# A change to a kernel

A Trainium2 kernel in Tile for eight cores. Each change is traced through the code before it is run; then its result is given, and at the end why.

## The inputs

From the reference program:

~~~python
kernel_name = 'mk_adaln_d1_jaxref_r8_e23f24'
_drawn_inputs = setup_float32
def setup_float32(seed: int=0):
    np.random.seed(seed)
    _w = jnp.asarray
    def _L0_attn_setup():
        import jax, jax.numpy as jnp
        import numpy as np
        HIDDEN = 128
        B, S = (8, 256)
        key = jax.random.key(0)
        k_in, k_w, k_b = jax.random.split(key, 3)
        inputs = jax.random.normal(k_in, (B, S, HIDDEN), dtype=jnp.float32)
        Wq = jax.random.normal(k_w, (HIDDEN, HIDDEN), dtype=jnp.float32) / np.sqrt(HIDDEN)
        bq = jax.random.normal(k_b, (HIDDEN,), dtype=jnp.float32) * 0.01
        return {'inputs': inputs, 'Wq': Wq, 'bq': bq}
    _L0_attn_in = _L0_attn_setup()
    def _L0_ffn_setup():
        import jax, jax.numpy as jnp
        import numpy as np
        B, S, H, FFN, E = (2, 256, 128, 512, 8)
        key = jax.random.key(0)
        k0, k1, k2, k3 = jax.random.split(key, 4)
        return {'hidden_states': jax.random.normal(k0, (B, S, H), dtype=jnp.float32), 'Wr': jax.random.normal(k1, (H, E), dtype=jnp.float32) * 0.02, 'br': jnp.zeros((E,), dtype=jnp.float32), 'W1': jax.random.normal(k2, (E, H, FFN), dtype=jnp.float32) * 0.02, 'W2': jax.random.normal(k3, (E, FFN, H), dtype=jnp.float32) * 0.02}
    _L0_ffn_in = _L0_ffn_setup()
    _L0_c = _w((lambda *s: np.random.randn(*s).astype(np.float32) * 0.05)(16, 128))
    _L0_wmod = _w((lambda *s: np.random.randn(*s).astype(np.float32) * 0.05)(128, 6 * 128) * 128 ** (-0.5))
    _d = {'L0_attn_inputs': _L0_attn_in['inputs'], 'L0_attn_Wq': _L0_attn_in['Wq'], 'L0_attn_bq': _L0_attn_in['bq'], 'L0_ffn_Wr': _L0_ffn_in['Wr'], 'L0_ffn_br': _L0_ffn_in['br'], 'L0_ffn_W1': _L0_ffn_in['W1'], 'L0_ffn_W2': _L0_ffn_in['W2'], 'L0_c': _L0_c, 'L0_wmod': _L0_wmod}
    _x0 = _d['L0_attn_inputs']
    _d['L0_attn_inputs'] = jax.random.normal(jax.random.fold_in(jax.random.key(0), 1), (16, 512, 128), dtype=_x0.dtype)
    del _x0
    return _d
def setup_float32(seed=0):
    import zlib
    import numpy as np
    out = dict(_drawn_inputs(seed))
    spreads = {'L0_ffn_br': (0.0, 0.8)}
    factors = {'L0_attn_bq': 8.0, 'L0_ffn_Wr': 8.0, 'L0_ffn_W1': 7.475, 'L0_ffn_W2': 7.415}
    for name, (base, spread) in spreads.items():
        noise = np.random.default_rng([zlib.crc32(name.encode()), seed]).standard_normal(out[name].shape)
        drawn = base * np.exp(spread * noise) if base else spread * noise
        out[name] = jnp.asarray(drawn.astype(out[name].dtype))
    for name, factor in factors.items():
        out[name] = (out[name] * factor).astype(out[name].dtype)
    return out
def setup_inputs():
    return {k: jnp.asarray(v).astype(jnp.bfloat16) for k, v in setup_float32(0).items()}
~~~

## The kernel

This version passes the check below.

~~~python
from concourse import mybir, bass
from concourse.bass import RemoteDMATransfer, Dst
from concourse.libnrt import get_dma_mask_from_physical, logical_to_physical_core_id, PhysicalAddress
BF=mybir.dt.bfloat16; F32=mybir.dt.float32; F16=mybir.dt.float16; I32=mybir.dt.int32
A=mybir.ActivationFunctionType; ALU=mybir.AluOpType; AX=mybir.AxisListType
ET=mybir.EngineType
NW = 15
NS = NW * 64
def input_shard_spec():
    return {"L0_attn_inputs": (("core_a", "core_b", "hbm"), None, None), "L0_c": (("core_a", "core_b", "hbm"), None)}
def kernel(tc, ins, outs):
    nc = tc.nc
    V, S, T, G = nc.vector, nc.scalar, nc.tensor, nc.gpsimd
    x, c, wmod = ins["L0_attn_inputs"], ins["L0_c"], ins["L0_wmod"]
    Wq, bq, Wr, br = ins["L0_attn_Wq"], ins["L0_attn_bq"], ins["L0_ffn_Wr"], ins["L0_ffn_br"]
    W1, W2 = ins["L0_ffn_W1"], ins["L0_ffn_W2"]
    with tc.sbuf_pool(name="const", bufs=1) as cp, tc.sbuf_pool(name="work", bufs=2) as wp, \
            tc.psum_pool(name="pbig", bufs=3) as pb, tc.psum_pool(name="psm", bufs=2) as ps:
        xa = cp.tile([128, 2, 4, 128], BF, name="xa")
        nc.sync.dma_start(out=xa[:], in_=x[:, :, :].flatten().rearrange("(b p j h) -> p b j h", b=2, p=128, h=128))
        rows = cp.tile([3, 128], BF, name="rows")
        nc.scalar.dma_start(out=rows[0:2, :], in_=c[:, :])
        nc.scalar.dma_start(out=rows[2:3, :], in_=bq[:].rearrange("(a h) -> a h", a=1))
        wm = cp.tile([128, 768], BF, name="wm")
        nc.scalar.dma_start(out=wm[:], in_=wmod[:, :])
        wq = cp.tile([128, 128], BF, name="wq")
        nc.sync.dma_start(out=wq[:], in_=Wq[:, :])
        wr = cp.tile([128, 8], BF, name="wr")
        nc.sync.dma_start(out=wr[:], in_=Wr[:, :])
        brt = cp.tile([1, 8], BF, name="brt")
        nc.sync.dma_start(out=brt[:], in_=br[:].rearrange("(a h) -> a h", a=1))
        w1 = cp.tile([128, 8, 512], BF, name="w1")
        nc.sync.dma_start(out=w1[:], in_=W1[:, :, :].rearrange("e h f -> h e f"))
        w2 = cp.tile([128, 8, 512], BF, name="w2")
        nc.sync.dma_start(out=w2[:], in_=W2[:, :, :].rearrange("e (p c) h -> p e (c h)", p=128))
        mine = cp.tile([128, 2, 512], BF, name="mine")
        gath = cp.tile([128, 2, 8, 512], BF, name="gath")
        ov = outs[0][:].flatten().rearrange("(r b p f) -> p r b f", r=8, b=2, p=128)
        onesb = cp.tile([128, 512], BF, name="onesb")
        V.memset(onesb[:], 1.0)
        onesf = cp.tile([128, 128], F32, name="onesf")
        V.memset(onesf[:], 1.0)
        idb = cp.tile([128, 128], BF, name="idb")
        G.affine_select(out=idb[:], in_=onesb[:, 0:128], pattern=[[1, 128]], compare_op=ALU.is_equal, fill=0.0, base=0, channel_multiplier=-1)
        ub = cp.tile([128, 128], BF, name="ub")
        G.affine_select(out=ub[:], in_=onesb[:, 0:128], pattern=[[1, 128]], compare_op=ALU.is_gt, fill=0.0, base=0, channel_multiplier=-1)
        o64 = cp.tile([128, 128], BF, name="o64")
        G.memset(o64[:], 1.0 / 64)
        id16 = cp.tile([128, 128], F16, name="id16")
        G.tensor_copy(id16[:], idb[:])
        iof = cp.tile([128, NS], F16, name="iof")
        G.iota(iof[:], pattern=[[1, NS]], base=0, channel_multiplier=0, allow_small_or_imprecise_dtypes=True)
        slc = cp.tile([128, 8], F32, name="slc")
        G.iota(slc[:], pattern=[[128, 8]], base=0, channel_multiplier=1, allow_small_or_imprecise_dtypes=True)
        eo = cp.tile([1, 4, 8], BF, name="eo")
        G.iota(eo[:], pattern=[[0, 4], [64, 8]], base=0, channel_multiplier=0, allow_small_or_imprecise_dtypes=True)
        eo2 = cp.tile([128, 8], F32, name="eo2")
        G.iota(eo2[:], pattern=[[-64, 8]], base=448, channel_multiplier=0, allow_small_or_imprecise_dtypes=True)
        mi = cp.tile([1, 7, 8], F32, name="mi")
        G.iota(mi[:], pattern=[[1, 7], [0, 8]], base=0, channel_multiplier=0, allow_small_or_imprecise_dtypes=True)
        cm = cp.tile([1, 8], BF, name="cm")
        V.memset(cm[:], -65.0 / 128)
        rst = cp.tile([128, 4, 8], F32, name="rst")
        V.memset(rst[:], 1.0)
        V.memset(rst[:, :, 0:1], 0.0)
        addc = cp.tile([128, 6, 2], F32, name="addc")
        V.memset(addc[:], 0.0)
        V.memset(addc[:, 1:5:3, :], 1.0)
        nov = [cp.tile([128, 9], I32, name=f"nov{b}") for b in range(2)]
        vx = [cp.tile([128, 4, 147], BF, name=f"vx{b}") for b in range(2)]
        for b in range(2):
            G.memset(nov[b][:, 0:1], 0)
            G.memset(vx[b][:, :, 137:138], 1.0)
        cT = cp.tile([128, 4], F32, name="cT")
        wqT = cp.tile([128, 128], F32, name="wqT")
        th = cp.tile([128, 2], F32, name="th")
        sil = cp.tile([128, 4], BF, name="sil")
        sf = cp.tile([128, 2], F32, name="sf")
        mod = cp.tile([128, 6, 2], F32, name="mod")
        sg = cp.tile([128, 2, 2], F32, name="sg")
        gg = cp.tile([128, 2, 2], F32, name="gg")
        nm1 = cp.tile([128, 8], F32, name="nm1")
        v1 = cp.tile([128, 8], F32, name="v1")
        rs1 = cp.tile([128, 8], F32, name="rs1")
        n1 = cp.tile([128, 8, 128], BF, name="n1")
        st = cp.tile([128, 8, 6], F32, name="st")
        mv = cp.tile([128, 8, 2], F32, name="mv")
        dga = cp.tile([128, 2, 128], BF, name="dga")
        xT = [cp.tile([128, 512], BF, name=f"xT{b}") for b in range(2)]
        gs = mod[:, 2:6:3, :]
        bqc = cT[:, 2:3]
        M = lambda i, b: mod[:, i, b:b + 1]
        MB = lambda i, n: mod[:, i, :].rearrange("p (b o) -> p b o", o=1).to_broadcast([128, 2, n])
        def rsqrt(v, y, n):
            t = wp.tile([128, 8], I32, name="rt")
            q = wp.tile([128, 8], F32, name="rq")
            yield V.tensor_single_scalar(out=t[:, 0:n], in_=v.bitcast(I32), scalar=1, op=ALU.logical_shift_right)
            yield V.tensor_scalar(out=y.bitcast(I32), in0=t[:, 0:n], scalar1=-1, scalar2=0x5f3759df, op0=ALU.mult, op1=ALU.add)
            for _ in range(2):
                yield V.tensor_tensor(out=q[:, 0:n], in0=y, in1=y, op=ALU.mult)
                yield V.scalar_tensor_tensor(out=q[:, 0:n], in0=q[:, 0:n], scalar=-0.5, in1=v, op0=ALU.mult, op1=ALU.mult)
                yield V.scalar_tensor_tensor(out=y, in0=q[:, 0:n], scalar=1.5, in1=y, op0=ALU.add, op1=ALU.mult)
        warm = pb.tile([128, 2, 512], F32, name="big")
        def heat(n):
            for _ in range(n):
                T.matmul(warm[:, 0, :], onesb[:, 0:128], onesb[:], start=True, stop=True)
        with tc.manual_schedule(engines={ET.DVE, ET.PE, ET.Activation}):
            heat(6)
            ptr = ps.tile([128, 512], BF, name="sm")
            T.transpose(ptr[:, 0:3], rows[:], idb[0:3, 0:3])
            px = ps.tile([128, 512], BF, name="sm")
            for j in range(4):
                T.transpose(px[:, j * 128:(j + 1) * 128], xa[:, 0, j, :], idb[:])
            T.transpose(ptr[:, 128:256], wq[:], idb[:])
            heat(3)
            def ln_stats(b):
                for k in range(4):
                    yield V.bn_stats(out=st[:, b * 4 + k, :], in_=xa[:, b, k, :])
                for k in range(4):
                    yield V.bn_aggr(out=mv[:, b * 4 + k, :], in_=st[:, b * 4 + k, :])
                sl = slice(b * 4, b * 4 + 4)
                yield V.tensor_scalar(out=v1[:, sl], in0=mv[:, sl, 1], scalar1=1e-5, scalar2=None, op0=ALU.add)
                yield V.tensor_scalar(out=nm1[:, sl], in0=mv[:, sl, 0], scalar1=-1.0, scalar2=None, op0=ALU.mult)
            def ln_apply(b):
                for k in range(b * 4, b * 4 + 4):
                    yield V.tensor_scalar(out=n1[:, k, :], in0=xa[:, b, k % 4, :], scalar1=nm1[:, k:k + 1], scalar2=rs1[:, k:k + 1], op0=ALU.add, op1=ALU.mult)
            for _ in ln_stats(0):
                pass
            V.tensor_copy(cT[:, 0:3], ptr[:, 0:3])
            S.activation(th[:], cT[:, 0:2], A.Tanh, scale=0.5)
            S.copy(xT[0][:], px[:])
            S.copy(wqT[:], ptr[:, 128:256])
            r0 = rsqrt(v1[:, 0:4], rs1[:, 0:4], 4)
            s1_ = ln_stats(1)
            next(r0); next(s1_); next(r0)
            V.scalar_tensor_tensor(out=sil[:, 0:2], in0=th[:], scalar=1.0, in1=cT[:, 0:2], op0=ALU.add, op1=ALU.mult)
            V.scalar_tensor_tensor(out=sf[:], in0=th[:], scalar=1.0, in1=cT[:, 0:2], op0=ALU.add, op1=ALU.mult)
            next(r0)
            V.tensor_tensor(out=sil[:, 2:4], in0=sf[:], in1=sil[:, 0:2], op=ALU.subtract)
            pm = ps.tile([128, 512], F32, name="sm")
            for i in (0, 1, 2, 5, 4, 3):
                for k in range(2):
                    T.matmul(pm[:, i * 2:i * 2 + 2], wm[:, i * 128:(i + 1) * 128], sil[:, k * 2:k * 2 + 2], start=(k == 0), stop=(k == 1))
            heat(2)
            next(s1_); next(r0); next(s1_); next(r0); next(s1_); next(r0)
            V.scalar_tensor_tensor(out=mod[:], in0=pm[:, 0:12].rearrange("p (a b) -> p a b", b=2), scalar=0.5, in1=addc[:], op0=ALU.mult, op1=ALU.add)
            next(r0)
            V.scalar_tensor_tensor(out=gg[:], in0=gs, scalar=-1.0, in1=gs, op0=ALU.mult, op1=ALU.max)
            V.tensor_scalar(out=sg[:], in0=gs, scalar1=0.0, scalar2=2.0, op0=ALU.is_ge, op1=ALU.mult)
            next(r0, None)
            V.tensor_scalar(out=gg[:], in0=gg[:], scalar1=0.25, scalar2=None, op0=ALU.max)
            for _ in ln_apply(0):
                pass
            V.scalar_tensor_tensor(out=gs, in0=sg[:], scalar=-1.0, in1=gg[:], op0=ALU.add, op1=ALU.mult)
            for _ in s1_:
                pass
            for b in range(2):
                V.tensor_scalar(out=dga[:, b, :], in0=idb[:], scalar1=M(2, b), scalar2=None, op0=ALU.mult)
        r1 = rsqrt(v1[:, 4:8], rs1[:, 4:8], 4)
        for _ in r1:
            pass
        R = cp.tile([128, 2, 18], F32, name="R")
        sums = cp.tile([128, 2, 35], F32, name="sums")
        gaw = cp.tile([128, 2, 9], F32, name="gaw")
        Rh = cp.tile([128, 2, 2, 18], BF, name="Rh")
        gbb = cp.tile([128, 2], BF, name="gbb")
        rb = cp.tile([128, 2, 35], F32, name="rb")
        gbr = cp.tile([128, 2, 128], F32, name="gbr")
        G.memset(R[:, :, 8:9], 1.0)
        def router_consts():
            wrb = wr[:].rearrange("p (o e) -> p o e", o=1).to_broadcast([128, 2, 8])
            V.tensor_tensor(out=R[:, :, 0:8], in0=wrb, in1=MB(4, 8), op=ALU.mult)
            V.tensor_tensor(out=gaw[:], in0=R[:, :, 0:9], in1=MB(2, 9), op=ALU.mult)
            V.tensor_tensor(out=sums[:, :, 27:35], in0=wrb, in1=MB(3, 8), op=ALU.mult)
            V.tensor_tensor(out=sums[0:1, :, 27:35], in0=sums[0:1, :, 27:35], in1=brt[:].rearrange("p (o e) -> p o e", o=1).to_broadcast([1, 2, 8]), op=ALU.add)
            V.tensor_scalar(out=sums[:, :, 0:8], in0=R[:, :, 0:8], scalar1=-1.0 / 128, scalar2=None, op0=ALU.mult)
            V.tensor_copy(gbb[:], mod[:, 5, :])
            pg = ps.tile([128, 512], F32, name="sm")
            T.matmul(pg[:, 0:18], wqT[:], gaw[:].rearrange("p b e -> p (b e)"), start=True, stop=True)
            gpre = pg[:, 0:18].rearrange("p (b e) -> p b e", b=2)
            V.tensor_tensor(out=R[:, :, 9:18], in0=gpre, in1=MB(1, 9), op=ALU.mult)
            V.tensor_tensor(out=sums[:, :, 18:27], in0=gpre, in1=MB(0, 9), op=ALU.mult)
            V.tensor_copy(Rh[:, 0], R[:])
            V.scalar_tensor_tensor(out=sums[:, :, 18:27], in0=gaw[:], scalar=bqc, in1=sums[:, :, 18:27], op0=ALU.mult, op1=ALU.add)
            V.tensor_copy(sums[:, :, 8:18], R[:, :, 8:18])
            V.tensor_tensor(out=Rh[:, 1], in0=R[:], in1=Rh[:, 0], op=ALU.subtract)
            T.matmul(pg[:, 64:134], onesf[:], sums[:].rearrange("p b e -> p (b e)"), start=True, stop=True)
            for b in range(2):
                T.matmul(pg[:, 256 + b * 128:384 + b * 128], gbb[:, b:b + 1].to_broadcast([128, 128]), idb[:], start=True, stop=True)
            V.tensor_copy(rb[:].rearrange("p b e -> p (b e)"), pg[:, 64:134])
            S.copy(gbr[:].rearrange("p a h -> p (a h)"), pg[:, 256:512])
        RB = lambda b, lo, hi: rb[:, b, lo:hi].rearrange("p (o e) -> p o e", o=1).to_broadcast([128, 4, hi - lo])
        CB = lambda ap, n: ap.rearrange("p (j o) -> p j o", o=1).to_broadcast([128, 4, n])
        fl = lambda t: t[:].rearrange("p j e -> p (j e)")
        scale = 128 ** -0.5
        w1v = w1[:].rearrange("p e (f c) -> p e c f", c=4)
        w2v = w2[:].rearrange("p e (c h) -> p e c h", c=4)
        def send(cc, b, h, nh):
            w = 512 // nh
            sl = slice(h * w, h * w + w)
            sem = cc.sems[b + h]
            for arm in tc.SwitchCoreId([ET.Pool, ET.SP], n=512):
                rank = arm.logical % 8
                base = arm.logical - rank
                def ph(r): return logical_to_physical_core_id((base + r) % 128, arm.node_id_4, trn_type="TRN2")
                p0 = ph(0)
                dpa = PhysicalAddress.from_phys(p0)
                mask = get_dma_mask_from_physical(arm.pa.phys, p0)
                cc.remote_dma_fused([RemoteDMATransfer(dma_engine_mask=mask, src=mine[:, b, sl], dsts=[Dst(gath[:, b, rank, sl], rid=dpa.rid, pnc=dpa.pnc, write_sem=sem.sem)])])
                if rank == 0:
                    tot = sum(bin(get_dma_mask_from_physical(ph(r), p0)).count("1") for r in range(8))
                    cc.wait_inc(sem, tot, acquire=[gath[:, b, :, sl]])
                    nc.sync.dma_start(out=ov[:, :, b, sl], in_=gath[:, b, :, sl])
        def batch(b, cc):
            if b == 1:
                px = ps.tile([128, 512], BF, name="sm")
                for j in range(4):
                    T.transpose(px[:, j * 128:(j + 1) * 128], xa[:, b, j, :], idb[:])
                S.copy(xT[b][:], px[:])
                for _ in ln_apply(b):
                    pass
            pt = ps.tile([128, 512], BF, name="sm")
            for j in range(4):
                T.transpose(pt[:, j * 128:(j + 1) * 128], n1[:, b * 4 + j, :], idb[:])
            hT = wp.tile([128, 512], BF, name="hT")
            S.activation(hT[:], pt[:], A.Identity, scale=M(1, b), bias=M(0, b))
            pq = ps.tile([128, 512], F32, name="sm")
            T.matmul(pq[:], wq[:], hT[:], start=True, stop=True)
            QT = wp.tile([128, 512], BF, name="QT")
            S.activation(QT[:], pq[:], A.Identity, bias=bqc)
            sT = [pb.tile([128, 2, 512], F32, name="big") for _ in range(2)]
            mx = wp.tile([128, 4], BF, name="mx")
            for j in range(4):
                T.matmul(sT[j // 2][:, j % 2, :], QT[:, j * 128:(j + 1) * 128], QT[:], start=True, stop=True)
            pv = ps.tile([128, 512], F32, name="sm")
            for j in range(4):
                T.matmul(pv[:, j * 128:(j + 1) * 128], QT[:, j * 128:(j + 1) * 128], dga[:, b, :], start=True, stop=True)
            S.copy(vx[b][:, :, 0:128], pv[:].rearrange("p (j h) -> p j h", j=4))
            for h in range(2):
                V.tensor_reduce(out=mx[:, h * 2:h * 2 + 2], in_=sT[h][:], op=ALU.max, axis=AX.X, negate=True)
            yield
            pr = ps.tile([128, 512], F32, name="sm")
            prv = pr[:, 0:72].rearrange("p (j e) -> p j e", j=4)
            for j in range(4):
                for k in range(2):
                    T.matmul(prv[:, j, :], xT[b][:, j * 128:(j + 1) * 128], Rh[:, k, b, :], start=(k == 0), stop=(k == 1))
            Lk = wp.tile([128, 4, 9], F32, name="Lk")
            V.tensor_tensor(out=Lk[:], in0=prv[:, :, 0:9], in1=RB(b, 18, 27), op=ALU.add)
            vw = wp.tile([128, 4, 9], F32, name="vw")
            V.tensor_tensor(out=vw[:], in0=RB(b, 9, 18), in1=CB(nm1[:, b * 4:b * 4 + 4], 9), op=ALU.mult)
            V.tensor_tensor(out=vw[:], in0=prv[:, :, 9:18], in1=vw[:], op=ALU.add)
            V.tensor_tensor(out=vw[:], in0=vw[:], in1=CB(rs1[:, b * 4:b * 4 + 4], 9), op=ALU.mult)
            V.tensor_copy(vx[b][:, :, 128:137], vw[:])
            V.tensor_tensor(out=vx[b][:, :, 138:147], in0=vw[:], in1=vx[b][:, :, 128:137], op=ALU.subtract)
            for j in range(4):
                for q in range(4):
                    T.matmul(sT[j // 2][:, j % 2, q * 128:(q + 1) * 128], mx[:, q:q + 1].to_broadcast([128, 128]), idb[:], start=False, stop=True, skip_group_check=True)
            PT = wp.tile([128, 4, 512], BF, name="PT")
            for h in range(2):
                S.activation(PT[:, 2 * h:2 * h + 2, :], sT[h][:], A.Exp, scale=scale)
            po = pb.tile([128, 2, 512], F32, name="big")
            pov = po[:].rearrange("p a (c n) -> p (a c) n", c=2)
            for j in range(4):
                for k in range(4):
                    T.matmul(pov[:, j, 0:147], PT[:, k, j * 128:(j + 1) * 128], vx[b][:, k, :], start=(k == 0), stop=(k == 3))
            if b == 1:
                gd = wp.tile([128, 1], F32, name="gd")
                S.activation(gd[:], PT[:, 3, 0:1], A.Gelu)
            yield
            dn = wp.tile([128, 4], F32, name="dn")
            V.reciprocal(out=dn[:], in_=pov[:, :, 137])
            ah = wp.tile([128, 4, 9], F32, name="ah")
            V.tensor_copy(ah[:], pov[:, :, 138:147])
            x2 = wp.tile([128, 4, 128], BF, name="x2")
            st2 = wp.tile([128, 4, 6], F32, name="st2")
            mv2 = wp.tile([128, 4, 2], F32, name="mv2")
            for j in range(4):
                V.scalar_tensor_tensor(out=x2[:, j, :], in0=pov[:, j, 0:128], scalar=dn[:, j:j + 1], in1=xa[:, b, j, :], op0=ALU.mult, op1=ALU.add)
            lg = wp.tile([128, 4, 9], F32, name="lg")
            V.tensor_tensor(out=lg[:], in0=ah[:], in1=pov[:, :, 128:137], op=ALU.add)
            for j in range(4):
                V.bn_stats(out=st2[:, j, :], in_=x2[:, j, :])
            V.tensor_tensor(out=lg[:], in0=lg[:], in1=CB(dn[:], 9), op=ALU.mult)
            for j in range(4):
                V.bn_aggr(out=mv2[:, j, :], in_=st2[:, j, :])
            v2 = wp.tile([128, 4], F32, name="v2")
            rs2 = wp.tile([128, 4], F32, name="rs2")
            V.tensor_scalar(out=v2[:], in0=mv2[:, :, 1], scalar1=1e-5, scalar2=None, op0=ALU.add)
            rr = rsqrt(v2[:], rs2[:], 4)
            next(rr)
            V.tensor_tensor(out=lg[:], in0=lg[:], in1=Lk[:], op=ALU.add)
            next(rr)
            u9 = wp.tile([128, 4, 8], F32, name="u9")
            V.tensor_tensor(out=u9[:], in0=RB(b, 0, 8), in1=lg[:, :, 8:9].to_broadcast([128, 4, 8]), op=ALU.mult)
            next(rr)
            l8 = wp.tile([128, 4, 8], F32, name="l8")
            V.tensor_tensor(out=l8[:], in0=lg[:, :, 0:8], in1=u9[:], op=ALU.add)
            for _ in rr:
                pass
            V.tensor_tensor(out=l8[:], in0=l8[:], in1=CB(rs2[:], 8), op=ALU.mult)
            V.tensor_tensor(out=l8[:], in0=l8[:], in1=RB(b, 27, 35), op=ALU.add)
            lm = wp.tile([128, 4], F32, name="lm")
            V.tensor_reduce(out=lm[:], in_=l8[:], op=ALU.max, axis=AX.X)
            eq = wp.tile([128, 4, 8], F32, name="eq")
            inc = wp.tile([128, 4, 8], F32, name="inc")
            mk = wp.tile([128, 4, 8], BF, name="mk")
            V.tensor_tensor(out=eq[:], in0=l8[:], in1=CB(lm[:], 8), op=ALU.is_equal)
            V.tensor_tensor_scan(out=fl(inc), data0=fl(rst), data1=fl(eq), initial=0.0, op0=ALU.mult, op1=ALU.add)
            V.scalar_tensor_tensor(out=mk[:], in0=inc[:], scalar=1.0, in1=eq[:], op0=ALU.is_equal, op1=ALU.mult)
            mp = wp.tile([128, 4], F32, name="mp")
            S.activation(mp[:], lm[:], A.Tanh, scale=0.5)
            yield
            pk = ps.tile([128, 512], F32, name="sm")
            for j in range(4):
                T.matmul(pk[:, 64:72], o64[:], mk[:, j, :], start=(j == 0), stop=False)
            T.matmul(pk[:, 64:72], onesb[0:1, 0:128], cm[:], start=False, stop=True)
            for o in (0, 32):
                pkv = pk[:, o:o + 32].rearrange("p (j e) -> p j e", j=4)
                T.matmul(pk[:, o:o + 32], ub[:], fl(mk), start=True, stop=False)
                for j in range(3):
                    T.matmul(pkv[:, j + 1:4, :], onesb[:, 0:128], mk[:, j:j + 1, :].to_broadcast([128, 3 - j, 8]), start=False, stop=(j == 2 and o == 0))
                if o:
                    T.matmul(pkv, onesb[0:1, 0:128], eo[:], start=False, stop=True)
            pk0 = pk[:, 0:32].rearrange("p (j e) -> p j e", j=4)
            pk1 = pk[:, 32:64].rearrange("p (j e) -> p j e", j=4)
            V.tensor_scalar(out=nov[b][:, 1:9], in0=pk[:, 64:72], scalar1=-0.49, scalar2=None, op0=ALU.max)
            oi = wp.tile([128, 9], F32, name="oi")
            V.tensor_tensor_scan(out=oi[:], data0=onesf[:, 0:9], data1=nov[b][:], initial=0.0, op0=ALU.mult, op1=ALU.add)
            cE = wp.tile([128, 8], F32, name="cE")
            V.scalar_tensor_tensor(out=cE[:], in0=oi[:, 0:8], scalar=64.0, in1=eo2[:], op0=ALU.mult, op1=ALU.add)
            ec = wp.tile([1, 7, 8], F32, name="ec")
            V.tensor_tensor(out=ec[:], in0=oi[0:1, 1:9].rearrange("p (o e) -> p o e", o=1).to_broadcast([1, 7, 8]), in1=mi[:], op=ALU.is_le)
            dd = wp.tile([128, 4, 8], F32, name="dd")
            V.scalar_tensor_tensor(out=dd[:], in0=pk0, scalar=64.0, in1=cE[:].rearrange("p (o e) -> p o e", o=1).to_broadcast([128, 4, 8]), op0=ALU.is_ge, op1=ALU.mult)
            es = wp.tile([1, 7], F32, name="es")
            V.tensor_reduce(out=es[:], in_=ec[:], op=ALU.add, axis=AX.X)
            V.tensor_tensor(out=dd[:], in0=dd[:], in1=pk1, op=ALU.add)
            ei = wp.tile([1, 7], I32, name="ei")
            V.tensor_scalar(out=ei[:], in0=es[:], scalar1=7.0, scalar2=None, op0=ALU.min)
            V.tensor_tensor(out=dd[:], in0=dd[:], in1=mk[:], op=ALU.mult)
            de = wp.tile([128, 4], F32, name="de")
            n2 = wp.tile([128, 4, 128], BF, name="n2")
            V.tensor_scalar(out=n2[:, 0, :], in0=x2[:, 0, :], scalar1=mv2[:, 0, 0:1], scalar2=rs2[:, 0:1], op0=ALU.subtract, op1=ALU.mult)
            V.tensor_reduce(out=de[:], in_=dd[:], op=ALU.add, axis=AX.X)
            for j in range(1, 4):
                V.tensor_scalar(out=n2[:, j, :], in0=x2[:, j, :], scalar1=mv2[:, j, 0:1], scalar2=rs2[:, j:j + 1], op0=ALU.subtract, op1=ALU.mult)
            _, ev = nc.values_load_multi_w_load_instructions(ei[0:1, 0:7], engines=[ET.SP], min_val=0, max_val=7, skip_runtime_bounds_check_because="clamped on device")
            s1 = wp.tile([128, 7, 512], BF, name="s1")
            s2 = wp.tile([128, 7, 512], BF, name="s2")
            for m in range(7):
                nc.sync.dma_start(out=s1[:, m, :], in_=W1[bass.ds(ev[m], 1), :, :].rearrange("e h f -> h (e f)"))
                nc.sync.dma_start(out=s2[:, m, :], in_=W2[bass.ds(ev[m], 1), :, :].rearrange("e (p c) h -> p (e c h)", p=128))
            d16 = wp.tile([128, 4], F16, name="d16")
            pe = wp.tile([128, 4, NS], BF, name="pe")
            for j in range(4):
                V.tensor_scalar(out=pe[:, j, :], in0=iof[:], scalar1=de[:, j:j + 1], scalar2=None, op0=ALU.is_equal)
            V.tensor_copy(d16[:], de[:])
            V.tensor_scalar(out=mp[:], in0=mp[:], scalar1=0.5, scalar2=0.5, op0=ALU.mult, op1=ALU.add)
            pX = pb.tile([128, 2, 512], F32, name="big")
            xs = wp.tile([128, NS], BF, name="xs")
            for h, w in ((0, 512), (1, NS - 512)):
                for j in range(4):
                    T.matmul(pX[:, h, 0:w], n2[:, j, :], pe[:, j, h * 512:h * 512 + w], start=(j == 0), stop=(j == 3))
                S.activation(xs[:, h * 512:h * 512 + w], pX[:, h, 0:w], A.Identity, scale=M(4, b), bias=M(3, b))
            pd = ps.tile([128, 512], F32, name="sm")
            for j in range(4):
                T.matmul(pd[:, j * 128:(j + 1) * 128], d16[:, j:j + 1].to_broadcast([128, 128]), id16[:], start=True, stop=True)
            dr = wp.tile([128, 512], F16, name="dr")
            S.copy(dr[:], pd[:])
            yield
            q = wp.tile([128, 8, 512], BF, name="q")
            for w in range(8):
                V.tensor_scalar(out=q[:, w, :], in0=dr[:], scalar1=slc[:, w:w + 1], scalar2=None, op0=ALU.is_equal)
            s1v = s1[:].rearrange("p e (f c) -> p e c f", c=4)
            s2v = s2[:].rearrange("p e (c h) -> p e c h", c=4)
            py = pb.tile([128, 2, 512], F32, name="big")
            gl = [wp.tile([128, 4, 4, 64], BF, name="gl", bufs=4) for _ in range(4)]
            Y = wp.tile([128, 8, 128], BF, name="Y")
            nwin = lambda g: min(4, NW - g * 4)
            def up(g):
                p1 = pb.tile([128, 4, 4, 64], F32, name="big")
                for i in range(nwin(g)):
                    w = g * 4 + i
                    for k in range(4):
                        lw = w1v[:, w, k, :] if w < 8 else s1v[:, w - 8, k, :]
                        T.matmul(p1[:, i, k, :], lw, xs[:, w * 64:w * 64 + 64], start=True, stop=True)
                S.activation(gl[g][:, 0:nwin(g)], p1[:, 0:nwin(g)], A.Gelu)
            def down(g):
                for i2 in range(2):
                    blk = g * 2 + i2
                    for k in range(4):
                        for i3 in range(2):
                            i = min(i2 * 2 + i3, nwin(g) - 1)
                            w = g * 4 + i
                            rw = w2v[:, w, k, :] if w < 8 else s2v[:, w - 8, k, :]
                            T.matmul(py[i3 * 64:i3 * 64 + 64, blk // 4, (blk % 4) * 128:(blk % 4) * 128 + 128], gl[g][:, i, k, :], rw, start=(k == 0), stop=(k == 3))
            up(0); up(1); down(0); up(2); down(1)
            S.copy(Y[:, 0:4, :].rearrange("p j h -> p (j h)"), py[:, 0, :])
            up(3); down(2); down(3)
            S.copy(Y[:, 4:8, :].rearrange("p j h -> p (j h)"), py[:, 1, :])
            yield
            fo = wp.tile([128, 4, 128], BF, name="fo")
            nh = 1 + b
            w_ = 4 // nh
            for h in range(nh):
                pf = ps.tile([128, 512], F32, name="sm")
                js = range(h * w_, h * w_ + w_)
                for j in js:
                    for w in range(8):
                        T.matmul(pf[:, j * 128:(j + 1) * 128], q[:, w, j * 128:(j + 1) * 128], Y[:, w, :], start=(w == 0), stop=(w == 7))
                for j in js:
                    V.scalar_tensor_tensor(out=fo[:, j, :], in0=pf[:, j * 128:(j + 1) * 128], scalar=mp[:, j:j + 1], in1=gbr[:, b, :], op0=ALU.mult, op1=ALU.mult)
                sl = slice(h * w_, h * w_ + w_)
                V.tensor_tensor(out=mine[:, b, h * w_ * 128:(h + 1) * w_ * 128], in0=fo[:, sl, :].rearrange("p j h -> p (j h)"), in1=x2[:, sl, :].rearrange("p j h -> p (j h)"), op=ALU.add)
                send(cc, b, h, nh)
        with tc.collective(replica_groups=[list(range(8))], shared_outs=[gath[:]], sems=3) as cc:
          with tc.manual_schedule(engines={ET.SP, ET.Pool}):
            B = [batch(0, cc), batch(1, cc)]
            for b in (0, "c", 0, 1, 0, 1, 0, 1, 0, 1, 0, 1, 1):
                if b == "c":
                    router_consts()
                else:
                    next(B[b], None)
~~~

## The check

Each version is built for the chip and then run in the instruction-level simulator with its race detector on. The run must end, and the outputs must be finite and agree with the reference within bounds. A version can fail by a data race, a semaphore race, a deadlock, NaN or inf, wrong values, a read of memory that it has not written, or a refusal by the build. The simulator fills memory that was never written with NaN and refuses most reads of bytes that still belong to an earlier tile. Tile gives a tile its slot at its first write; tiles of one tag take their slots in the order in which the code first writes them, while other ready work may be reordered; a deadlock over slots is found when the kernel is built.

## Change 1, to the kernel above

~~~diff
--- before.py
+++ after.py
@@ -92,14 +92,7 @@
         M = lambda i, b: mod[:, i, b:b + 1]
         MB = lambda i, n: mod[:, i, :].rearrange("p (b o) -> p b o", o=1).to_broadcast([128, 2, n])
         def rsqrt(v, y, n):
-            t = wp.tile([128, 8], I32, name="rt")
-            q = wp.tile([128, 8], F32, name="rq")
-            yield V.tensor_single_scalar(out=t[:, 0:n], in_=v.bitcast(I32), scalar=1, op=ALU.logical_shift_right)
-            yield V.tensor_scalar(out=y.bitcast(I32), in0=t[:, 0:n], scalar1=-1, scalar2=0x5f3759df, op0=ALU.mult, op1=ALU.add)
-            for _ in range(2):
-                yield V.tensor_tensor(out=q[:, 0:n], in0=y, in1=y, op=ALU.mult)
-                yield V.scalar_tensor_tensor(out=q[:, 0:n], in0=q[:, 0:n], scalar=-0.5, in1=v, op0=ALU.mult, op1=ALU.mult)
-                yield V.scalar_tensor_tensor(out=y, in0=q[:, 0:n], scalar=1.5, in1=y, op0=ALU.add, op1=ALU.mult)
+            yield G.tensor_scalar(out=y, in0=v, scalar1=-0.5, scalar2=None, op0=ALU.pow)
         warm = pb.tile([128, 2, 512], F32, name="big")
         def heat(n):
             for _ in range(n):
@@ -132,19 +125,19 @@
             S.copy(wqT[:], ptr[:, 128:256])
             r0 = rsqrt(v1[:, 0:4], rs1[:, 0:4], 4)
             s1_ = ln_stats(1)
-            next(r0); next(s1_); next(r0)
+            next(r0, None); next(s1_); next(r0, None)
             V.scalar_tensor_tensor(out=sil[:, 0:2], in0=th[:], scalar=1.0, in1=cT[:, 0:2], op0=ALU.add, op1=ALU.mult)
             V.scalar_tensor_tensor(out=sf[:], in0=th[:], scalar=1.0, in1=cT[:, 0:2], op0=ALU.add, op1=ALU.mult)
-            next(r0)
+            next(r0, None)
             V.tensor_tensor(out=sil[:, 2:4], in0=sf[:], in1=sil[:, 0:2], op=ALU.subtract)
             pm = ps.tile([128, 512], F32, name="sm")
             for i in (0, 1, 2, 5, 4, 3):
                 for k in range(2):
                     T.matmul(pm[:, i * 2:i * 2 + 2], wm[:, i * 128:(i + 1) * 128], sil[:, k * 2:k * 2 + 2], start=(k == 0), stop=(k == 1))
             heat(2)
-            next(s1_); next(r0); next(s1_); next(r0); next(s1_); next(r0)
+            next(s1_); next(r0, None); next(s1_); next(r0, None); next(s1_); next(r0, None)
             V.scalar_tensor_tensor(out=mod[:], in0=pm[:, 0:12].rearrange("p (a b) -> p a b", b=2), scalar=0.5, in1=addc[:], op0=ALU.mult, op1=ALU.add)
-            next(r0)
+            next(r0, None)
             V.scalar_tensor_tensor(out=gg[:], in0=gs, scalar=-1.0, in1=gs, op0=ALU.mult, op1=ALU.max)
             V.tensor_scalar(out=sg[:], in0=gs, scalar1=0.0, scalar2=2.0, op0=ALU.is_ge, op1=ALU.mult)
             next(r0, None)
@@ -287,12 +280,12 @@
             rs2 = wp.tile([128, 4], F32, name="rs2")
             V.tensor_scalar(out=v2[:], in0=mv2[:, :, 1], scalar1=1e-5, scalar2=None, op0=ALU.add)
             rr = rsqrt(v2[:], rs2[:], 4)
-            next(rr)
+            next(rr, None)
             V.tensor_tensor(out=lg[:], in0=lg[:], in1=Lk[:], op=ALU.add)
-            next(rr)
+            next(rr, None)
             u9 = wp.tile([128, 4, 8], F32, name="u9")
             V.tensor_tensor(out=u9[:], in0=RB(b, 0, 8), in1=lg[:, :, 8:9].to_broadcast([128, 4, 8]), op=ALU.mult)
-            next(rr)
+            next(rr, None)
             l8 = wp.tile([128, 4, 8], F32, name="l8")
             V.tensor_tensor(out=l8[:], in0=lg[:, :, 0:8], in1=u9[:], op=ALU.add)
             for _ in rr:
~~~

### Trace

1. The diff, hunk by hunk.
 - Hunk 1: the `rsqrt` body loses the `wp` tiles `rt` and `rq` and eight VectorE instructions. It gains one yield, `G.tensor_scalar(out=y, in0=v, scalar1=-0.5, scalar2=None, op0=ALU.pow)`. It touches `v1`, `rs1`, `v2`, `rs2`.
 - Hunk 2: the seven calls to `next(r0)` get a `None` default. `next(s1_)` is unaltered.
 - Hunk 3: the three calls to `next(rr)` in `batch` get a `None` default.
 - No PSUM bank, explicit semaphore, shape or index is altered.

2. Generator trips, first use.
 - `r0 = rsqrt(v1[:, 0:4], rs1[:, 0:4], 4)` emits nothing when created.
 - In `next(r0, None); next(s1_); next(r0, None)` the first call emits the power. The third finds the generator exhausted and returns `None`.
 - All later calls also return `None`, so no StopIteration is raised.
 - `n` is now unused, which is legal Python.
 - `s1_` yields 4 + 4 + 2 = 10 times. It is advanced once, then three times, and `for _ in s1_` takes the other six. Its order among VectorE instructions stays legal: the stats of chunks 4..7, then the aggregates, then `v1[:, 4:8]` and `nm1[:, 4:8]`.

3. Is `v1[:, 0:4]` written before the power reads it?
 - `for _ in ln_stats(0): pass` runs to its end earlier in the code. Its ninth yield writes `v1[:, sl]` with `sl = slice(0, 4)`.
 - The writer is VectorE and the reader is now GpSimd, so a cross-engine wait is needed. Both accesses go through tiles in the traced context, and the framework derives semaphores from tile accesses.
 - The block's `manual_schedule(engines={ET.DVE, ET.PE, ET.Activation})` names engines whose order is set. No line turns off dependency tracking, and the block already relies on waits between `ptr` on TensorE and `cT` on VectorE.
 - The read is ordered after the write.

4. Who reads `rs1[:, 0:4]`?
 - `ln_apply(0)` uses `scalar2=rs1[:, k:k + 1]` for k = 0..3 on VectorE. The power was emitted long before that, so program order is write then read.
 - VectorE now waits there for GpSimd. Could that wait form a cycle? The power needs only `v1[:, 0:4]`, and VectorE wrote it earlier in its own fixed order.
 - GpSimd is not in the manual set of this block. Its other work ahead of the power in the code is `affine_select`, `iota`, `memset` and `tensor_copy`. These need at most `onesb`, which a VectorE memset near the top writes, or earlier GpSimd results.
 - Nothing on GpSimd ahead of the power needs a VectorE instruction that comes after `ln_apply(0)`. The arrow only goes forward.

5. Second use: `r1 = rsqrt(v1[:, 4:8], rs1[:, 4:8], 4)`.
 - It is drained by `for _ in r1` after the manual block.
 - Its input was written when `for _ in s1_` ended, inside that block.
 - Readers are `ln_apply(1)` in stage 1 of batch 1 and `CB(rs1[:, 4:8], 9)` in its stage 2, both emitted later.
 - The two powers write disjoint columns 0..3 and 4..7 of `rs1`, four fp32 or 16 bytes each, so neither overwrites the other.

6. Third use, in `batch`.
 - `v2` is written by VectorE with 1e-5 added. `rr` is then created, and its first `next` emits the power into `rs2[:]`, [128, 4]. The other `next` calls and `for _ in rr` emit nothing.
 - The first reader of `rs2` is `CB(rs2[:], 8)`, after the loop. Later readers are `rs2[:, 0:1]` and `rs2[:, j:j + 1]` in stage 4.
 - Every read follows the sole writer in the code. No NaN fill is read, because all four columns on all 128 partitions are covered.

7. Slots.
 - `v2` and `rs2` have one tile per batch in a pool with `bufs=2`, so batch 0 and batch 1 take separate slots.
 - The first write of `rs2` moves to GpSimd, but no batch needs another's slot released.
 - The removed `rt` and `rq` had four uses each across the calls. Removing them frees waits and space. The later `q` tile in `batch` has its own name, and the helper's local `q` was never shared with it.

8. Is GpSimd order inside `manual_schedule(engines={ET.SP, ET.Pool})` a danger?
 - The list `(0, "c", 0, 1, 0, 1, 0, 1, 0, 1, 0, 1, 1)` gives: batch 0 stage 1, constants, 0/2, 1/1, 0/3, 1/2, 0/4, 1/3, 0/5, 1/4, 0/6, 1/5, 1/6.
 - The powers sit in 0/3 and 1/3. The sends, through `tc.SwitchCoreId([ET.Pool, ET.SP], n=512)`, sit in 0/6 and 1/6.
 - So the fixed GpSimd order is power 0, power 1, send of batch 0, two sends of batch 1.
 - First trip: power 0 waits for `v2` of batch 0, from `st2`, `x2` and `po` of stages 2 and 3. None of these needs a send.
 - Second trip: power 1 waits for batch 1's stages 1 to 3. These need `rs1[:, 4:8]` (done), PSUM slots and ordinary engines, not the batch 0 send.
 - Last trip: batch 0's send waits for `mine[:, 0, :]`, and no power comes after any send.

9. Does a PSUM slot make power 1 depend on batch 0's send?
 - Batch 1 stage 3 allocates no PSUM, and its `po` is from 1/2. Batch 0's later tiles `pX` (0/4), `py` and `p1` (0/5) use the three `big` slots. `pX` may have to wait for batch 1's `sT`, and later ones for `po` of batch 1.
 - The last reads of batch 1's `po` are VectorE instructions up to `lg`, which precede the use of `rs2`. `po` is released without the power, and the power does not read PSUM.
 - No new edge enters that ring.

10. SP side.
 - Register loads of `ei` in stage 4 depend on routing, and so on `rs2` and the power. Batch 0's load comes at 0/4 and batch 1's at 1/4, each after its own power in code.
 - SP's `cc.wait_inc` and output DMA come only in 0/6 and 1/6. SP never holds GpSimd back from a power.

11. Operand legality.
 - `v` and `y` are SBUF fp32 and GpSimd touches no PSUM here, so the ban that the Trainium skill's PSUM page puts on GpSimd is kept.
 - Offsets are multiples of 4 bytes. Inputs and outputs begin at partition 0, and strides are unit.
 - `scalar1=-0.5, scalar2=None` has the same form as other single-op calls.
 - Is `pow` accepted on GpSimd? The Trainium skill does not say. The engine is software cores, and no printed line shows a refusal, so a small doubt stays open.

12. GpSimd neighbours.
 - The skill's GPSIMD page warns that consecutive Pool instructions do not synchronise the eight cores. Here each element is read and written on its own partition, the input comes from VectorE, and no neighbour reads another core's output.
 - Sharing a port with VectorE costs time only. The removed VectorE instructions took with them only chains through `rt`, `rq` and `y`.

13. Values.
 - The old code made x^-0.5 from the shift constant and two Newton steps. The new code states x^-0.5 directly.
 - The base is a variance plus 1e-5, so it is positive and gives neither NaN nor inf.
 - The relative difference is a few parts in a million. In routing `rs2` scales all eight logits of a token alike before the bias, and the new result lies nearer to the exact root.

14. Weighing. No race, cycle, unwritten read or value fault was found. The riskiest new access is the GpSimd write of `rs2` read by VectorE. `V.tensor_tensor(out=l8[:], in0=l8[:], in1=CB(rs2[:], 8), op=ALU.mult)` closes it as a tracked tile read after the write. The remaining doubt is whether the build takes `ALU.pow` on this engine. The forecast is a pass, with a build refusal as the main alternative.

Verdict before the run: it passes the check (chance of passing: 83 in 100).

### Result

The version was refused by the build.

~~~text
AssertionError: tensor_scalar on nc.gpsimd: op0=pow and op1=bypass must each be one of bypass, add, subtract, mult, max, min, is_equal, is_gt, is_ge, is_le, is_lt, the Pool engine's TENSOR_SCALAR op set (neuron-cc: NCC_IXCG966 "Instruction engine check failed (Pool)"; a bit-vector op pair is a Vector-engine-only form there, NCC_IBIR766). not_equal and the bit-vector ops run on nc.vector.tensor_scalar; divide, pow, mod and abs_max on neither engine's tensor_scalar
~~~

## Trying a fix

The message rejects `op0=pow` in a `tensor_scalar` on `nc.gpsimd`; `op1=bypass`, from `scalar2=None`, is in the Pool set. The only printed `pow` is the new line of `rsqrt`, first emitted by `next(r0, None)`, so every call shares the fault. Moving it to VectorE would not help, since the message excludes pow in `tensor_scalar` on both engines. To keep `rsqrt` off VectorE, the repair can build an inverse square root from allowed GpSimd ops. The shift is a bit-vector op and also barred there. Multiplying the integer view by -0.5 and adding 0x5f3759df gives nearly the same seed, and two Newton steps need only mult and add. That takes 1 + 2 * 4 = 9 instructions, while `r0` is advanced only eight times, so one yield on a per-instruction basis would be lost. Everything must be emitted by the first advance.

~~~diff
--- before.py
+++ after.py
@@ -93,5 +93,12 @@
         MB = lambda i, n: mod[:, i, :].rearrange("p (b o) -> p b o", o=1).to_broadcast([128, 2, n])
         def rsqrt(v, y, n):
-            yield G.tensor_scalar(out=y, in0=v, scalar1=-0.5, scalar2=None, op0=ALU.pow)
+            q = wp.tile([128, 8], F32, name="rq")
+            G.tensor_scalar(out=y.bitcast(I32), in0=v.bitcast(I32), scalar1=-0.5, scalar2=0x5f3759df, op0=ALU.mult, op1=ALU.add)
+            for _ in range(2):
+                G.tensor_tensor(out=q[:, 0:n], in0=y, in1=y, op=ALU.mult)
+                G.tensor_tensor(out=q[:, 0:n], in0=q[:, 0:n], in1=v, op=ALU.mult)
+                G.tensor_scalar(out=q[:, 0:n], in0=q[:, 0:n], scalar1=-0.5, scalar2=1.5, op0=ALU.mult, op1=ALU.add)
+                G.tensor_tensor(out=y, in0=y, in1=q[:, 0:n], op=ALU.mult)
+            yield
         warm = pb.tile([128, 2, 512], F32, name="big")
         def heat(n):
~~~

Only mult and add remain in the Pool tensor_scalar calls, and the first advance emits all nine instructions before any reader. `rq` restores 32 bytes per partition per slot, as in the passing kernel. Its four uses end on GpSimd, before any send. The fp32 rounding of the integer view shifts the seed by some hundred units at most, which two Newton steps absorb. The main risk is how GpSimd treats an int32 operand with a fractional scalar. Chance of passing: 83 in 100.

The patched version passed the check.

The run confirms that the build takes mult and add on GpSimd, the int32 view with a fractional scalar included, and that the values stay in bounds; the patched version was not run on a chip. The patch cures the fault and keeps `rsqrt` off VectorE, but gives up the single instruction for nine. "Everything must be emitted by the first advance" is false: one of `r0`'s eight advances could emit two instructions.

## Why change 1 failed

The rule that decides the case comes from the message: an op has to belong to the set of the instruction on its engine, and the build compares them before anything runs. Before the change, the shift stood in `V.tensor_single_scalar` and the rest of `rsqrt` used mult and add on VectorE, so no line of it met the Pool set.

On a chip. The build refuses this version, so no program exists and nothing reaches a chip.

The trace in hindsight. Step 11 went wrong. It asked the right question, "Is `pow` accepted on GpSimd?", then let it go with "no printed line shows a refusal, so a small doubt stays open". It took "the same form as other single-op calls" as support. Those printed calls are on `V` and use `add`, `mult`, `max`, `is_equal` and the like. None uses pow, and none is a `G.tensor_scalar`. The new line thus had no precedent for its engine, instruction and op together; that was visible in the code, though only the checker's op set decides it.

Step 14 named the build refusal as the main alternative but gave it too little weight.

One smaller slip: step 10 writes of `cc.wait_inc` as SP's, but by default that call only declares the count and executes nothing on any engine; what waits is the output DMA, which reads the `acquire=` buffer on SP. Its conclusion stands.

To carry over. When a change brings in an ALU op that the passing kernel never uses in that instruction on that engine, check it against that engine's op set for that exact instruction: here pow was refused in `tensor_scalar` on GpSimd, while mult and add were accepted there.
